# A change to a kernel

A Trainium2 kernel in raw Bass. Each change is traced through the code before it is run; then its result is given, and at the end why.

## The inputs

From the reference program:

~~~python
kernel_name = 'mk_early_fusion_d2_tok_img1024_r4_e2e7c2'
~~~

The reference program's inputs, by name, type and shape:

~~~text
x: float32 [4, 512, 256, 4]
txt: float32 [4, 128, 256]
L0_tok_weight: float32 [256, 4]
L0_tok_weighted_sum: float32 [256, 256]
L0_attn_w_qkv: float32 [768, 256]
L0_attn_w_proj: float32 [256, 256]
L0_attn_b_proj: float32 [256]
L0_attn_rel_bias_table: float32 [32, 16]
L0_ffn_W_fc: float32 [1024, 256]
L0_ffn_W_proj: float32 [256, 1024]
L1_attn_W_in: float32 [256, 512]
L1_attn_W_x: float32 [256, 288]
L1_attn_W_dt: float32 [256, 256]
L1_attn_b_dt: float32 [256]
L1_attn_A_log: float32 [256, 16]
L1_attn_D_param: float32 [256]
L1_attn_W_out: float32 [256, 256]
L1_attn_ln_g: float32 [256]
L1_attn_ln_b: float32 [256]
L1_ffn_fast_b: float32 [16, 16]
L1_ffn_w_fc: float32 [1024, 256]
L1_ffn_w_proj: float32 [256, 1024]
L1_ffn_u: float32 [1024, 16]
L1_ffn_v: float32 [16, 256]
L1_ffn_gate: float32 []
~~~

## The kernel

This version passes the check below. Parts that the changes do not touch are left out, as marked.

~~~python
from contextlib import ExitStack, contextmanager
import concourse.bass as bass
from concourse import mybir
F32 = mybir.dt.float32
BF16 = mybir.dt.bfloat16
ALU = mybir.AluOpType
ACT = mybir.ActivationFunctionType
P = 128
B, TOK_IMG, TOK_TXT, E = 4, 512, 128, 256
L = TOK_IMG + TOK_TXT
NT = L // P
KC = E // P
ND = 4
H, DH = 16, 16
HG = 4
# ... lines 16 to 18 left out
NS = 16
DG = P // NS
RANK = 16
BUCKETS, MAXD = 32, 128
STRIP = 512
NEAR = 3 * P
BIAS_PITCH = NEAR + 3 * P
BLOCKS = 6
Q_PARTS = [0, 0, 0, 1, 1, 2]
K_PARTS = [0, 1, 2, 0, 1, 0]
MAX_ROW = BLOCKS * DH
FAR_ROW = MAX_ROW + 3
N_FAR = 3 * NT
# ... lines 32 to 40 stand in the diff
    with ExitStack() as c:
        sems = [c.enter_context(nc.semaphore(n)) for n in names]
        with nc.Block() as block:
            yield (block, *sems)
        for s in sems:
            nc.gpsimd.sem_clear(s)
        nc.all_engine_barrier()
class Chain:
    def __init__(self, eng, sem):
        self.eng, self.sem, self.n = eng, sem, 0
# ... lines 51 to 58 stand in the diff
class Norm:
    NAMES = ("var_ready", "ln_done", "guess_ready", "normed")
    def __init__(self, small, base, src, sems):
        self.src, (self.var_ready, self.ln_done, self.guess_ready, self.normed) = src, sems
        self.sums = small[:, base:base + NT * 6].rearrange("p (t s) -> p t s", t=NT)
        self.mv = small[:, base + 32:base + 32 + 2 * NT].rearrange("p (t s) -> p t s", t=NT)
        self.small, self.base = small, base
    def column(self, kind, i):
        a = self.base + 48 + 8 * ("var", "guess", "tmp", "rstd").index(kind) + i
        return self.small[:, a:a + 1]
    def mean(self, i):
# ... lines 70 to 96 stand in the diff
def program(nc, t, out):
    ctx = ExitStack()
    with ctx:
        def sb(name, shape, dt=F32):
            return ctx.enter_context(nc.sbuf_tensor(name, shape, dt))
        pair = [ctx.enter_context(nc.psum_tensor(f"pair{i}", [P, 1024], F32)) for i in range(4)]
        wqkv = sb("wqkv", [P, KC, 3 * E])
        wproj = sb("wproj", [P, KC, E])
        bproj = sb("bproj", [P, E])
        wfc = sb("wfc", [P, KC, FH])
        wpj = sb("wpj", [P, FC, E])
        win = sb("win", [P, KC, 2 * E])
        wx = sb("wx", [P, KC, E + 2 * NS])
        wxb = sb("wxb", [P, KC, P])
        wxc = sb("wxc", [P, KC, P])
        wdt = sb("wdt", [P, KC, E])
        wout = sb("wout", [P, KC, E])
        bdt = sb("bdt", [P, KC])
        dparam = sb("dparam", [P, KC])
        a_rep = sb("a_rep", [P, E // DG])
        ln_g = sb("ln_g", [P, E])
        ln_b = sb("ln_b", [P, E])
        wfc2 = sb("wfc2", [P, KC, FH])
        wpj2 = sb("wpj2", [P, FC, E])
        ident = sb("ident", [P, P])
# ... lines 122 to 127 stand in the diff
        y_tok = sb("y_tok", [P, NT, E])
        y_ft = sb("y_ft", [P, KC, L])
        small = sb("small", [P, 256])
        mparts = sb("mparts", [P, HG * NT, 3], BF16)
        arena = sb("arena", [P, ARENA])
        def area(at, shape, dt=F32, parts=P):
            n = 1
            for s in shape:
                n *= s
            words = n if dt == F32 else n // 2
            ap = arena[0:parts, at:at + words]
            if dt != F32:
                ap = ap.bitcast(dt)
            if len(shape) > 1:
                names = [f"d{i}" for i in range(len(shape))]
                ap = ap.rearrange(f"p ({' '.join(names)}) -> p {' '.join(names)}",
                                  **dict(zip(names[1:], shape[1:])))
            assert at + words <= ARENA
            return ap, at + words
# ... lines 147 to 153 left out
        dd_dram = dram("dd_dram", (2, E, 3, L), BF16)
        hid_words = FC * L
        xt, at = area(hid_words, [ND * KC, TOK_IMG])
# ... lines 157 to 166 left out
        tab, at = area(0, [H], parts=BUCKETS)
        onehot, at1 = area(at, [words], parts=BUCKETS)
        strips = arena[SP_:SP_ + H, 0:words]
        ws, _ = area(at1, [KC, E])
# ... lines 171 to 173 left out
        fbT, at = area(at_free, [RANK], parts=RANK)
        vv, at = area(at, [E], parts=RANK)
        uT, at = area(at, [FH], parts=RANK)
        gate, at = area(at, [1], parts=RANK)
        p1, at = area(at, [E], parts=RANK)
        ones, at = area(max(at, at_free + far_words), [P])
# ... lines 180 to 184 left out
        with stage(nc, "consts_in", "zeroed", "strips_full", "strips_out", "skew_out", "near_in",
# ... lines 186 to 205 left out
            def _(sp):
# ... lines 207 to 209 left out
                for n, skew in enumerate((skew_k, skew_q)):
                    src = strips[:, n * STRIP:(n + 1) * STRIP].unsqueeze(1).to_broadcast([H, P, STRIP])
                    sp.dma_start(skew, src).then_inc(skew_out, 16)
                sp.wait_ge(skew_out, 32)
                sp.wait_ge(zeroed, 1)
                for n, (skew, dst) in enumerate((
# ... lines 216 to 218 left out
                    src = bass.AP(skew.tensor, P - 1, [[STRIP - 1, P], [P * STRIP, H], [1, NEAR]])
                    sp.dma_start(dst, src).then_inc(near_in, 16)
                load_x(sp, slice(0, 1), x_in)
                sp.wait_ge(near_in, 32)
                sp.wait_ge(x_in, 16 * XL)
                sp.wait_ge(loaded, 16 * n_plain)
# ... lines 225 to 230 stand in the diff
                    for c in range(KC):
                        pool.tensor_tensor(w2[:, d * KC + c, :], ws[:, c, :], wd[:, d, :], ALU.mult)\
                            .then_inc(w2_ready, 1)
                pool.wait_ge(wx_in, 32)
                for i in range(DG):
                    for dst, a in ((wxb, E), (wxc, E + NS)):
                        pool.tensor_copy(dst[:, :, i * NS:(i + 1) * NS], wx[:, :, a:a + NS])\
                            .then_inc(padded, 1)
            @block.scalar
            def _(act):
                act.preload_act_table_set("natural_log_exp_and_others")
                for dst, src in ((wfc2[:, :, :], t["wfc2"]), (wpj2[:, :, :], t["wpj2"]),
                                 (fbT, t["fbT"]), (vv, t["v"]), (uT, t["uT"]),
                                 (gate, t["gate"].to_broadcast([RANK, 1]))):
                    act.dma_start(dst, src).then_inc(ternary_in, 16)
                act.dma_start(ws, t["ws"]).then_inc(mix_in, 16)
                act.dma_start(wd, t["wd"].unsqueeze(0).to_broadcast([P, ND, E])).then_inc(mix_in, 16)
                act.dma_start(wx[:, :, :], t["wx"]).then_inc(wx_in, 16)
                act.dma_start(a_rep[:, :], t["a_log"]).then_inc(wx_in, 16)
                for dst, src in plain:
                    act.dma_start(dst, src).then_inc(loaded, 16)
                act.wait_ge(ternary_in, 96)
                for n in range(KC + 2):
                    if n:
                        act.wait_ge(abs_used, n)
                    src = wfc2[:, n, :] if n < KC else wpj2[:, (n - KC) * 4:(n - KC) * 4 + 4, :]\
                        .rearrange("p c o -> p (c o)")
                    act.activation(wabs, src, ACT.Abs).then_inc(abs_done, 1)
                act.wait_ge(wx_in, 32)
                act.activation(a_rep[:, :], a_rep[:, :], ACT.Exp).then_inc(a_exp, 1)
# ... lines 261 to 269 left out
                act.dma_start(win[:, :, :], t["win"]).then_inc(late_in, 16)
# ... lines 271 to 274 left out
            def _(pe):
# ... lines 276 to 283 left out
                for n in range(KC):
                    pe.wait_ge(abs_done, n + 1)
# ... lines 286 to 289 left out
                for n in range(2):
                    pe.wait_ge(abs_done, KC + n + 1)
# ... lines 292 to 305 left out
            def _(dve):
# ... lines 307 to 332 left out
                for c in range(KC):
                    step(ternary(wfc2[:, c, :], scale2, upper, lower))
                    dve.wait_ge(rank_sum, c + 1)
                    step(dve.tensor_tensor(wfc2[:, c, :], wfc2[:, c, :], pair[2 + c][:, :], ALU.add))
                step(dve.tensor_scalar(scale2[:, 0:E], pair[1][:, 0:E], 1.0 / FH, 1e-5, ALU.mult, ALU.max))
# ... lines 338 to 341 left out
                                                 for x in (upper, lower))).then_inc(ternary_done, 1)
                dve.wait_ge(a_exp, 1)
                step(dve.tensor_scalar(a_rep[:, :], a_rep[:, :], -1.0, None, ALU.mult))
                dve.wait_ge(late_in, 32)
# ... lines 346 to 351 stand in the diff
            if n >= len(TURN_BANKS):
                pe.wait_ge(turned_out, n - len(TURN_BANKS) + 1)
            for c in range(KC):
                last = pe.matmul(bank(TURN_BANKS[n % len(TURN_BANKS)])[:, c * P:(c + 1) * P],
                                 src[:, i, c * P:(c + 1) * P], ident[:, :], start=True, stop=True,
                                 is_transpose=True)
            last.then_inc(turned, 1)
        def keep_turned(act, i, n, sems):
            turned, turned_out = sems
            act.wait_ge(turned, n + 1)
            act.activation(y_ft[:, :, i * P:(i + 1) * P],
                           bank(TURN_BANKS[n % len(TURN_BANKS)]).rearrange("p (c t) -> p c t", c=KC),
                           ACT.Copy).then_inc(turned_out, 1)
        def mlp_stage(w_up, w_down, consume, names=(), after_products=None,
                      after_relu=None, after_squares=None):
            hid, at = area(0, [FC, L])
            with stage(nc, "up_full", "relu_done", "squared", "down_full", "chain", *names) as \
                    (block, up_full, relu_done, squared, down_full, chain, *more):
                @block.tensor
                def _(pe):
# ... lines 372 to 379 left out
                    for i in range(NT):
                        for f in range(FC):
                            if i == 0:
                                pe.wait_ge(squared, f + 1)
# ... lines 384 to 389 left out
                def _(act):
                    for f in range(FC):
                        act.wait_ge(up_full, f + 1)
                        act.activation(hid[:, f, :], pair[f % 4][:, 0:L], ACT.Relu).then_inc(relu_done, 1)
# ... lines 394 to 396 left out
                def _(pool):
                    for f in range(FC):
                        pool.wait_ge(relu_done, f + 1)
                        pool.tensor_tensor(hid[:, f, :], hid[:, f, :], hid[:, f, :], ALU.mult)\
                            .then_inc(squared, 1)
# ... lines 402 to 404 left out
        with nc.Fori(0, B) as b:
            with stage(nc, "txt_in", "mixed", "mixed_out", "turned", "turned_out", "chain",
                       *Norm.NAMES) as \
                    (block, txt_in, mixed, mixed_out, turned, turned_out, chain, *norm_sems):
                turns = (turned, turned_out)
                norm = Norm(small, 0, h, norm_sems)
                order = [NT - 1, *range(NT - 1)]
                @block.sync
                def _(sp):
# ... lines 414 to 417 left out
                def _(pe):
                    for n, i in enumerate(order):
                        if n:
                            for c in range(ND * KC):
                                last = pe.matmul(bank(i), xt[:, c, i * P:(i + 1) * P], w2[:, c, :],
                                                 start=c == 0, stop=c == ND * KC - 1)
                            last.then_inc(mixed, 1)
                        if n >= 2:
                            pe.wait_ge(norm.normed, n - 1)
                            turn(pe, y_tok, order[n - 2], n - 2, turns)
                    for n in (NT - 2, NT - 1):
                        pe.wait_ge(norm.normed, n + 1)
                        turn(pe, y_tok, order[n], n, turns)
                @block.scalar
                def _(act):
                    for n, i in enumerate(order):
# ... lines 434 to 440 stand in the diff
                        keep_turned(act, order[n], n, turns)
                @block.vector
                def _(dve):
                    step = Chain(dve, chain)
                    for n, i in enumerate(order):
                        if n:
# ... lines 447 to 456 stand in the diff
                       *Norm.NAMES) as \
                    (block, turned, turned_out, proj_full, bias_added, chain, *norm_sems):
                turns = (turned, turned_out)
                norm = Norm(small, 0, h, norm_sems)
                @block.tensor
                def _(pe):
                    for i in range(NT):
                        turn(pe, y_tok, i, i, turns)
                    for i in range(NT):
                        pe.wait_ge(turned_out, i + 1)
                        for k in range(KC):
                            last = pe.matmul(bank(i), y_ft[:, k, i * P:(i + 1) * P], wproj[:, k, :],
                                             start=k == 0, stop=k == KC - 1)
                        last.then_inc(proj_full, 1)
                    for i in range(NT):
                        pe.wait_ge(norm.normed, i + 1)
                        turn(pe, y_tok, i, NT + i, turns)
                @block.scalar
# ... lines 475 to 486 stand in the diff
                        pool.tensor_tensor(h[:, i, :], h[:, i, :], bproj[:, :], ALU.add)\
                            .then_inc(bias_added, 1)
# ... lines 489 to 534 stand in the diff
                return pool.tensor_tensor(h[:, i, :], h[:, i, :], ci, ALU.add)
            def turn_normed(pe, more):
                y_out, pool_done, pool_chain, turned, turned_out, *norm_sems = more
                norm = Norm(small, 0, h, norm_sems)
                for n, i in enumerate(order):
                    pe.wait_ge(norm.normed, n + 1)
                    turn(pe, y_tok, i, n, (turned, turned_out))
            def take_down(act, down_full, at, more):
                y_out, pool_done, pool_chain, turned, turned_out, *norm_sems = more
                norm = Norm(small, 0, h, norm_sems)
                y = spike_areas(at)[0]
# ... lines 546 to 585 stand in the diff
                    (block, out_full, beta_added, turned, turned_out, chain, *norm_sems):
                turns = (turned, turned_out)
                inner = Norm(small, 0, res, norm_sems[:len(Norm.NAMES)])
                outer = Norm(small, 128, h, norm_sems[len(Norm.NAMES):])
                @block.tensor
                def _(pe):
                    for i in range(NT):
                        for k in range(KC):
                            last = pe.matmul(bank(i), gz[:, k, i * P:(i + 1) * P], wout[:, k, :],
                                             start=k == 0, stop=k == KC - 1)
                        last.then_inc(out_full, 1)
                    for i in range(NT):
                        pe.wait_ge(outer.normed, i + 1)
# ... lines 599 to 611 stand in the diff
                        pool.tensor_tensor(h[:, i, :], h[:, i, :], ln_b[:, :], ALU.add)\
                            .then_inc(beta_added, 1)
# ... lines 614 to 637 stand in the diff
                def _(dve):
                    for i in range(NT):
                        dve.wait_ge(down_full, i + 1)
                        dve.tensor_tensor(h[:, i, :], h[:, i, :], bank(i), ALU.add).then_inc(added, 1)
                @block.sync
                def _(sp):
# ... lines 644 to 653 left out
def attention(nc, t, area, pair, bank, wqkv, y_tok, y_ft, bias_k, bias_q, ident, neg_ident, small,
# ... lines 655 to 662 left out
    o_sb, _ = area(a3, [L])
    part, at = area(a2, [2, 3, L], BF16)
    rest, _ = area(at, [2, L])
# ... lines 666 to 688 left out
    number, order, nth, seen = {}, [], {}, {}
# ... lines 690 to 700 left out
    with stage(nc, "qk_full", "high_done", "mid_in", "mid_done", "parts_done", "parts_out0",
# ... lines 702 to 719 left out
        def _(sp):
# ... lines 721 to 725 left out
            def load(g):
# ... lines 727 to 729 left out
                for side, parts in ((0, Q_PARTS), (1, K_PARTS)):
                    for blk, prt in enumerate(parts):
                        src = qk_dram[side, g * HG * DH:(g + 1) * HG * DH, prt, :]
# ... lines 733 to 752 left out
        def _(pool):
            pool.memset(vaug[:, :, :, DH:2 * DH], 1.0).then_inc(ones_set, 1)
        @block.tensor
        def _(pe):
# ... lines 757 to 771 left out
            for e in events:
                kind, g, i = e
# ... lines 774 to 813 left out
        def _(dve):
# ... lines 815 to 822 left out
            for e in events:
                kind, g, i = e
# ... lines 825 to 849 left out
                elif kind == "keep":
                    dve.wait_ge(value_done, NT * (g + 1))
                    dve.tensor_copy(o_sb, pair[3][:, 0:L]).then_inc(kept, 1)
                elif kind == "den":
                    sums = slot(e)[:, 0:L].rearrange("p (t g r) -> p t g r", t=NT, g=HG)
                    if g:
                        dve.wait_ge(den_done, g)
                    dve.reciprocal(rden, sums[:, :, :, DH:DH + 1]).then_inc(den_ready, 1)
# ... lines 858 to 863 left out
        def _(act):
            for u in range(4):
# ... lines 866 to 868 left out
                act.activation(part[:, u % 2, 0, :], pair[u][:, 0:L], ACT.Copy).then_inc(high_done, 1)
                act.wait_ge(mid_in, u + 1)
                act.activation(part[:, u % 2, 1, :], rest[:, u % 2, :], ACT.Copy).then_inc(mid_done, 1)
            for i in range(NT):
                act.wait_ge(v_full, i + 1)
                act.activation(vaug[:, i, :, 0:DH], bank(i).rearrange("p (h r) -> p h r", h=H),
                               ACT.Copy).then_inc(v_out, 1)
            for done in parts_out:
                act.wait_ge(done, 32)
            for e in events:
                kind, g, i = e
                if kind == "turn":
                    act.wait_ge(full, number[e] + 1)
                    act.activation(stack[MAX_ROW:FAR_ROW, g % SLOTS, 0, i, :],
                                   slot(e)[MAX_ROW:FAR_ROW, 0:L], ACT.Copy).then_inc(turn_done, 1)
                elif kind == "exp":
                    n = nth[e]
                    act.wait_ge(biased, n + 1)
# ... lines 887 to 894 stand in the diff
    xs, at = area(0, [KC, L])
    gz, at = area(at, [KC, L])
    b_rep, at = area(at, [L])
    c_rep, a4 = area(at, [L])
    delta, at = area(a4, [KC, L])
    u_in, at = area(at, [KC, L])
    e_in, at = area(at, [KC, L])
    dpart, a5 = area(at, [2, 3, L], BF16)
    dstack, _ = area(a5, [KC, 2, NR, L], BF16)
# ... lines 904 to 920 stand in the diff
        stack_in = (stack_in0, stack_in1)
        kinds = [("x", 0), ("x", 1), ("raw", 0), ("raw", 1), ("u", 0), ("u", 1), ("z", 0), ("z", 1),
                 ("b", 0), ("c", 0)]
        @block.tensor
        def _(pe):
            for n, (kind, c) in enumerate(kinds):
                if n == 2:
                    pe.wait_ge(in_out, 2)
                if n == 4:
                    pe.wait_ge(in_out, 4)
                if n >= 5:
                    pe.wait_ge(in_out, n - 3)
                w = {"z": (win, E + c * P), "x": (win, c * P), "b": (wxb, 0), "c": (wxc, 0),
                     "raw": (wx, c * P), "u": (wdt, c * P)}[kind]
                src = {"z": y_ft, "x": y_ft, "u": raw}.get(kind, xs)
# ... lines 936 to 938 left out
                last.then_inc(in_full, 1)
# ... lines 940 to 949 left out
            pe.wait_ge(z_exp, KC)
            pe.wait_ge(in_out, 8)
            for n in range(groups):
# ... lines 953 to 957 left out
                matmul_wide(pe, pair[2 * n % 3], sel_rep[:, s, :], dstack[0:96, c, 0, r, :], True, True)\
# ... lines 959 to 961 left out
                matmul_wide(pe, pair[(2 * n + 1) % 3], sel_rep[:, s, :], dstack[0:96, c, 1, r, :], True,
                            True).then_inc(full, 1)
                if n % NR == NR - 1 and n >= 2 * NR - 1:
                    sum_states(n // NR - 1)
# ... lines 966 to 972 stand in the diff
                    act.activation(gz[:, c, :], src, ACT.Copy).then_inc(z_out, 1)
                    act.activation(z_e[:, c, :], src, ACT.Exp, scale=-1.0).then_inc(z_exp, 1)
                elif kind == "u":
                    act.activation(u_in[:, c, :], src, ACT.Identity, bias=bdt[:, c:c + 1])\
                       .then_inc(in_out, 1)
                    act.wait_ge(in_out, 5 + c)
                    act.activation(e_in[:, c, :], u_in[:, c, :], ACT.Abs).then_inc(abs_done, 1)
                    act.wait_ge(abs_done, c + 1)
                    act.activation(e_in[:, c, :], e_in[:, c, :], ACT.Exp, scale=-1.0).then_inc(neg_exp, 1)
# ... lines 982 to 987 stand in the diff
                if n >= 2:
                    act.wait_ge(parts_out[q], 16)
# ... lines 990 to 996 stand in the diff
                gd = c * per_chunk + r * SUB + s
                act.wait_ge(full, 2 * n + 1)
                if n >= 2:
                    act.wait_ge(scan_done, n - 1)
                act.activation(d_a[:, n % 2, :], pair[2 * n % 3][:, 0:L], ACT.Exp,
                               scale=a_rep[:, gd:gd + 1]).then_inc(da_done, 1)
        @block.vector
# ... lines 1004 to 1043 stand in the diff
                                         in1=pair[3][:, 0:L], op0=ALU.mult, op1=ALU.add).then_inc(y_kept, 1)
                dve.wait_ge(y_kept, c + 1)
                step(dve.tensor_tensor(gz[:, c, :], xs[:, c, :], gz[:, c, :], ALU.mult))
            dve.wait_ge(parts_done, 2 * KC)
            for n in range(groups):
# ... lines 1049 to 1051 left out
                dve.tensor_tensor(d_bx[:, n % 2, :], pair[(2 * n + 1) % 3][:, 0:L], b_rep, ALU.mult)\
# ... lines 1053 to 1060 left out
                dve.tensor_tensor_scan(hs[n % NH], d_a[:, n % 2, :], d_bx[:, n % 2, :], 0.0,
                                       ALU.mult, ALU.add).then_inc(scan_done, 1)
# ... lines 1063 to 1066 left out
        def _(pool):
            for n in range(groups):
                pool.wait_ge(scan_done, n + 1)
                pool.tensor_tensor(hs[n % NH], hs[n % NH], c_rep, ALU.mult).then_inc(hc_done, 1)
        @block.sync
        def _(sp):
            for c in range(KC):
# ... lines 1074 to 1077 left out
                if c:
                    sp.wait_ge(z_done, KC)
                for q in range(2):
                    sp.wait_ge(parts_out[q], 16 * (c + 1))
                    for prt in range(3):
                        src = dd_dram[q, c * P:(c + 1) * P, prt, :]
                        sp.dma_start(dstack[32 * prt:32 * prt + 32, c, q, :, :],
                                     src.rearrange("(g f) t -> f g t", f=32)).then_inc(stack_in[c], 16)
# ... lines 1086 to 1097 left out
def constants():
# ... lines 1099 to 1115 left out
    sel_rep = np.zeros((3, 32, 4, P), np.uint16)
    sel_sum = np.zeros((P, 4, 32), np.float32)
# ... lines 1118 to 1157 left out
~~~

## The check

Each version is built for the chip and then run in the instruction-level simulator with its race detector on. The run must end, and the outputs must be finite and agree with the reference within bounds. A version can fail by a data race, a semaphore race, a deadlock, NaN or inf, wrong values, a read of memory that it has not written, or a refusal by the build. The simulator fills memory that was never written with NaN and refuses most reads of bytes that still belong to an earlier tile.

## Change 1, to the kernel above

~~~diff
--- before.py
+++ after.py
@@ -32,9 +32,9 @@
 ROWS = FAR_ROW + N_FAR
 EPS = 1e-5
 LOWEST = -3.0e38
-LOG1P = [1.0, -0.4999990463256836, 0.33330005407333374, -0.24954558908939362, 0.19678117334842682,
-         -0.15311862528324127, 0.10614264756441116, -0.057064201682806015, 0.019907161593437195,
-         -0.003256378462538123]
+LOG1P = [(1.0093577070655049, 1.1060628190751394), (-0.08225206353411255, 3.257470044899798),
+         (-1.4247362846237057, 2.7021046943689124), (-2.3216872545161626, 0.43240703465616905)]
+LOG1P_SCALE = 0.005232682994752573 ** (1 / (2 * len(LOG1P)))
 ARENA = 14784
 @contextmanager
 def stage(nc, *names):
@@ -51,8 +51,9 @@
     def note(self, ins):
         ins.then_inc(self.sem, 1)
         self.n += 1
-    def wait(self):
-        self.eng.wait_ge(self.sem, self.n)
+    def wait(self, width=1):
+        if self.n >= width:
+            self.eng.wait_ge(self.sem, self.n - width + 1)
     def __call__(self, ins):
         self.note(ins)
         self.wait()
@@ -70,27 +71,45 @@
         return self.mv[:, i, 0:1]
     def rstd(self, i):
         return self.column("rstd", i)
-    def stats(self, dve, step, i):
-        step(dve.bn_stats(self.sums[:, i, :], self.src[:, i, :]))
-        step(dve.bn_aggr(self.mv[:, i, :], self.sums[:, i, :]))
-        dve.tensor_scalar(self.column("var", i), self.mv[:, i, 1:2], EPS, None, ALU.add)\
-           .then_inc(self.var_ready, 1)
-    def guess(self, act, i, n):
-        act.wait_ge(self.var_ready, n + 1)
-        act.activation(self.column("guess", i), self.column("var", i), ACT.Ln).then_inc(self.ln_done, 1)
-        act.wait_ge(self.ln_done, n + 1)
-        act.activation(self.column("guess", i), self.column("guess", i), ACT.Exp, scale=-0.5)\
-           .then_inc(self.guess_ready, 1)
-    def refine(self, dve, step, i, n):
-        var, guess, tmp, rstd = (self.column(k, i) for k in ("var", "guess", "tmp", "rstd"))
-        dve.wait_ge(self.guess_ready, n + 1)
-        step(dve.tensor_scalar(tmp, guess, guess, var, ALU.mult, ALU.mult))
-        step(dve.tensor_scalar(tmp, tmp, -0.5, 1.5, ALU.mult, ALU.add))
-        step(dve.tensor_tensor(rstd, guess, tmp, ALU.mult))
-    def apply(self, dve, step, i, n, out):
-        self.refine(dve, step, i, n)
-        dve.tensor_scalar(out[:, i, :], self.src[:, i, :], self.mean(i), self.rstd(i),
-                          ALU.subtract, ALU.mult).then_inc(self.normed, 1)
+    def stats(self, dve, step, tiles):
+        for i in tiles:
+            step.wait(len(tiles))
+            step.note(dve.bn_stats(self.sums[:, i, :], self.src[:, i, :]))
+        for i in tiles:
+            step.wait(len(tiles))
+            step.note(dve.bn_aggr(self.mv[:, i, :], self.sums[:, i, :]))
+        for j, i in enumerate(tiles):
+            step.wait(len(tiles) - j)
+            dve.tensor_scalar(self.column("var", i), self.mv[:, i, 1:2], EPS, None, ALU.add)\
+               .then_inc(self.var_ready, 1)
+    def guess(self, act, tiles, n):
+        for j, i in enumerate(tiles):
+            act.wait_ge(self.var_ready, n + j + 1)
+            act.activation(self.column("guess", i), self.column("var", i), ACT.Ln)\
+               .then_inc(self.ln_done, 1)
+        for j, i in enumerate(tiles):
+            act.wait_ge(self.ln_done, n + j + 1)
+            act.activation(self.column("guess", i), self.column("guess", i), ACT.Exp, scale=-0.5)\
+               .then_inc(self.guess_ready, 1)
+    def refine(self, dve, step, tiles, n):
+        for j, i in enumerate(tiles):
+            var, guess, tmp = (self.column(k, i) for k in ("var", "guess", "tmp"))
+            dve.wait_ge(self.guess_ready, n + j + 1)
+            step.note(dve.tensor_scalar(tmp, guess, guess, var, ALU.mult, ALU.mult))
+        for i in tiles:
+            tmp = self.column("tmp", i)
+            step.wait(len(tiles))
+            step.note(dve.tensor_scalar(tmp, tmp, -0.5, 1.5, ALU.mult, ALU.add))
+        for i in tiles:
+            step.wait(len(tiles))
+            step.note(dve.tensor_tensor(self.rstd(i), self.column("guess", i), self.column("tmp", i),
+                                        ALU.mult))
+    def apply(self, dve, step, tiles, n, out):
+        self.refine(dve, step, tiles, n)
+        for j, i in enumerate(tiles):
+            step.wait(len(tiles) - j)
+            dve.tensor_scalar(out[:, i, :], self.src[:, i, :], self.mean(i), self.rstd(i),
+                              ALU.subtract, ALU.mult).then_inc(self.normed, 1)
 def matmul_wide(pe, out, lhsT, rhs, start, stop):
     pe.matmul(out[:, 0:512], lhsT, rhs[:, 0:512], start=start, stop=stop)
     return pe.matmul(out[:, 512:L], lhsT, rhs[:, 512:L], start=start, stop=stop)
@@ -122,6 +141,7 @@
         neg_ident = sb("neg_ident", [P, P], BF16)
         sel_rep = sb("sel_rep", [3 * 32, 4, P], BF16)
         sel_sum = sb("sel_sum", [P, 4, 32])
+        shifts = sb("shifts", [P, len(LOG1P)])
         bias_k = sb("bias_k", [P, H, NEAR])
         bias_q = sb("bias_q", [P, NEAR + H * BIAS_PITCH])
         h = sb("h", [P, NT, E])
@@ -225,6 +245,8 @@
             @block.gpsimd
             def _(pool):
                 pool.memset(ones, 1.0).then_inc(ones_set, 1)
+                for i, (a, _) in enumerate(LOG1P):
+                    pool.memset(shifts[:, i:i + 1], LOG1P_SCALE * a).then_inc(padded, 1)
                 pool.memset(bias_q[:, :], 0.0).then_inc(zeroed, 1)
                 pool.wait_ge(mix_in, 32)
                 for d in range(ND):
@@ -346,6 +368,7 @@
                 step(dve.tensor_scalar(wqkv[:, :, 0:E], wqkv[:, :, 0:E], DH ** -0.5, None, ALU.mult))
         def bank(i):
             return pair[i // 2][:, i % 2 * 512:i % 2 * 512 + E]
+        PAIRS = [tuple(range(i, min(i + 2, NT))) for i in range(0, NT, 2)]
         TURN_BANKS = (5, 6, 7)
         def turn(pe, src, i, n, sems):
             turned, turned_out = sems
@@ -434,7 +457,7 @@
                         if n:
                             act.wait_ge(mixed, i + 1)
                             act.activation(h[:, i, :], bank(i), ACT.Copy).then_inc(mixed_out, 1)
-                        norm.guess(act, i, n)
+                        norm.guess(act, [i], n)
                         if n >= 2:
                             keep_turned(act, order[n - 2], n - 2, turns)
                     for n in (NT - 2, NT - 1):
@@ -447,10 +470,10 @@
                             dve.wait_ge(mixed_out, i + 1)
                         else:
                             dve.wait_ge(txt_in, 16)
-                        norm.stats(dve, step, i)
+                        norm.stats(dve, step, [i])
                         if n:
-                            norm.apply(dve, step, order[n - 1], n - 1, y_tok)
-                    norm.apply(dve, step, order[-1], NT - 1, y_tok)
+                            norm.apply(dve, step, [order[n - 1]], n - 1, y_tok)
+                    norm.apply(dve, step, [order[-1]], NT - 1, y_tok)
             attention(nc, t, area, pair, bank, wqkv, y_tok, y_ft, bias_k, bias_q, ident, neg_ident,
                       small, mparts, qk_dram, far_dram)
             with stage(nc, "turned", "turned_out", "proj_full", "bias_added", "chain",
@@ -475,12 +498,12 @@
                 def _(act):
                     for i in range(NT):
                         keep_turned(act, i, i, turns)
-                    for i in range(NT):
-                        norm.guess(act, i, i)
-                        if i >= 2:
-                            keep_turned(act, i - 2, NT + i - 2, turns)
-                    for i in (NT - 2, NT - 1):
-                        keep_turned(act, i, NT + i, turns)
+                    norm.guess(act, PAIRS[0], 0)
+                    for g, tiles in enumerate(PAIRS):
+                        if g + 1 < len(PAIRS):
+                            norm.guess(act, PAIRS[g + 1], PAIRS[g + 1][0])
+                        for i in tiles:
+                            keep_turned(act, i, NT + i, turns)
                 @block.gpsimd
                 def _(pool):
                     for i in range(NT):
@@ -489,46 +512,52 @@
                 @block.vector
                 def _(dve):
                     step = Chain(dve, chain)
-                    for i in range(NT):
-                        dve.wait_ge(bias_added, i + 1)
-                        dve.wait_ge(proj_full, i + 1)
-                        step(dve.tensor_tensor(h[:, i, :], h[:, i, :], bank(i), ALU.add))
-                        norm.stats(dve, step, i)
-                        if i:
-                            norm.apply(dve, step, i - 1, i - 1, y_tok)
-                    norm.apply(dve, step, NT - 1, NT - 1, y_tok)
-            POOL_TILES = (1,)
-            order = [0, 2, 3, 1, 4]
+                    for g, tiles in enumerate(PAIRS):
+                        for i in tiles:
+                            dve.wait_ge(bias_added, i + 1)
+                            dve.wait_ge(proj_full, i + 1)
+                            step.note(dve.tensor_tensor(h[:, i, :], h[:, i, :], bank(i), ALU.add))
+                        norm.stats(dve, step, tiles)
+                        if g:
+                            norm.apply(dve, step, PAIRS[g - 1], PAIRS[g - 1][0], y_tok)
+                    norm.apply(dve, step, PAIRS[-1], PAIRS[-1][0], y_tok)
+            POOL_TILE = 0
+            SPIKE_PAIRS = ((1, 2), (3, 4))
+            groups = ((1, 2), (3, 4, 0))
+            order = [i for tiles in groups for i in tiles]
             def spike_areas(at):
                 y, at = area(at, [NT, E])
                 mem, at = area(at, [NT, E])
                 drive, at = area(at, [NT, E])
                 count, at = area(at, [NT, E])
                 return y, mem, drive, count
-            def spike_tile(eng, step, i, at):
-                yi, mi, di, ci = (x[:, i, :] for x in spike_areas(at))
-                step(eng.tensor_scalar(ci, yi, 1.0, None, ALU.is_gt))
-                m = yi
+            def spike_tiles(dve, step, tiles, at):
+                y, mem, drive, count = spike_areas(at)
+                def both(out, in0, scalar, in1, op0, op1, **kw):
+                    for i in tiles:
+                        step.wait(len(tiles))
+                        step.note(dve.scalar_tensor_tensor(out=out[:, i, :], in0=in0[:, i, :],
+                                                           scalar=scalar, in1=in1[:, i, :], op0=op0,
+                                                           op1=op1, **kw))
+                for i in tiles:
+                    step.note(dve.tensor_scalar(count[:, i, :], y[:, i, :], 1.0, None, ALU.is_gt))
+                m = y
                 for s in range(4):
-                    step(eng.scalar_tensor_tensor(out=di, in0=m, scalar=0.9, in1=yi,
-                                                  op0=ALU.mult, op1=ALU.add))
-                    step(eng.scalar_tensor_tensor(out=mi, in0=m, scalar=1.0, in1=di,
-                                                  op0=ALU.is_gt, op1=ALU.subtract, reverse1=True))
-                    m = mi
-                    step(eng.scalar_tensor_tensor(out=ci, in0=m, scalar=1.0, in1=ci,
-                                                  op0=ALU.is_gt, op1=ALU.add))
-                return eng.scalar_tensor_tensor(out=h[:, i, :], in0=ci, scalar=0.2,
-                                                in1=h[:, i, :], op0=ALU.mult, op1=ALU.add)
+                    both(drive, m, 0.9, y, ALU.mult, ALU.add)
+                    both(mem, m, 1.0, drive, ALU.is_gt, ALU.subtract, reverse1=True)
+                    m = mem
+                    both(count, m, 1.0, count, ALU.is_gt, ALU.add)
+                both(h, count, 0.2, h, ALU.mult, ALU.add)
             def spike_tile_pool(pool, step, i, at):
                 yi, mi, ri, ci = (x[:, i, :] for x in spike_areas(at))
-                step(pool.tensor_scalar(ri, yi, 1.0, None, ALU.is_gt))
                 step(pool.tensor_scalar(ci, yi, 1.0, None, ALU.is_gt))
-                m = yi
+                m, r = yi, ci
                 for s in range(4):
                     step(pool.tensor_scalar(mi, m, 0.9, None, ALU.mult))
                     m = mi
                     step(pool.tensor_tensor(mi, mi, yi, ALU.add))
-                    step(pool.tensor_tensor(mi, mi, ri, ALU.subtract))
+                    step(pool.tensor_tensor(mi, mi, r, ALU.subtract))
+                    r = ri
                     step(pool.tensor_scalar(ri, mi, 1.0, None, ALU.is_gt))
                     step(pool.tensor_tensor(ci, ci, ri, ALU.add))
                 step(pool.tensor_scalar(ci, ci, 0.2, None, ALU.mult))
@@ -546,40 +575,34 @@
                 for i in range(NT):
                     act.wait_ge(down_full, i + 1)
                     act.activation(y[:, i, :], bank(i), ACT.Copy).then_inc(y_out, 1)
-                    if i >= 2:
-                        norm.guess(act, order[i - 2], i - 2)
-                keep_turned(act, order[0], 0, (turned, turned_out))
-                for n in range(1, NT):
-                    if n + 2 < NT:
-                        norm.guess(act, order[n + 2], n + 2)
-                    keep_turned(act, order[n], n, (turned, turned_out))
+                norm.guess(act, groups[0], 0)
+                norm.guess(act, groups[1], len(groups[0]))
+                for n, i in enumerate(order):
+                    keep_turned(act, i, n, (turned, turned_out))
             def pool_spikes(pool, at, more):
                 y_out, pool_done, pool_chain, turned, turned_out, *norm_sems = more
                 step = Chain(pool, pool_chain)
-                for i in POOL_TILES:
-                    pool.wait_ge(y_out, i + 1)
-                    spike_tile_pool(pool, step, i, at).then_inc(pool_done, 1)
+                pool.wait_ge(y_out, POOL_TILE + 1)
+                spike_tile_pool(pool, step, POOL_TILE, at).then_inc(pool_done, 1)
             def spikes(block, down_full, chain, at, more):
                 y_out, pool_done, pool_chain, turned, turned_out, *norm_sems = more
                 norm = Norm(small, 0, h, norm_sems)
                 @block.vector
                 def _(dve):
                     step = Chain(dve, chain)
-                    for n, i in enumerate(order):
-                        if i in POOL_TILES:
-                            dve.wait_ge(pool_done, POOL_TILES.index(i) + 1)
-                        else:
-                            dve.wait_ge(y_out, i + 1)
-                            step(spike_tile(dve, step, i, at))
-                        norm.stats(dve, step, i)
-                        if n:
-                            norm.apply(dve, step, order[n - 1], n - 1, y_tok)
-                    norm.apply(dve, step, order[-1], NT - 1, y_tok)
+                    for g, tiles in enumerate(SPIKE_PAIRS):
+                        dve.wait_ge(y_out, tiles[-1] + 1)
+                        spike_tiles(dve, step, tiles, at)
+                        if g:
+                            dve.wait_ge(pool_done, 1)
+                        norm.stats(dve, step, groups[g])
+                    norm.apply(dve, step, groups[0], 0, y_tok)
+                    norm.apply(dve, step, groups[1], len(groups[0]), y_tok)
             mlp_stage(wfc, wpj, spikes,
                       ("y_out", "pool_done", "pool_chain", "turned", "turned_out", *Norm.NAMES),
                       turn_normed, take_down, pool_spikes)
-            gz, a4 = state_space(nc, area, pair, win, wx, wxb, wxc, wdt, bdt, dparam, a_rep, sel_rep,
-                                 sel_sum, y_ft, dd_dram)
+            gz, a4 = state_space(nc, area, pair, win, wx, wxb, wxc, wdt, bdt, dparam, a_rep, shifts,
+                                 sel_rep, sel_sum, y_ft, dd_dram)
             res, at = area(a4, [NT, E])
             with stage(nc, "out_full", "beta_added", "turned", "turned_out", "chain",
                        *Norm.NAMES, *(n + "2" for n in Norm.NAMES)) as \
@@ -599,13 +622,14 @@
                         turn(pe, y_tok, i, i, turns)
                 @block.scalar
                 def _(act):
-                    for n in range(NT + 2):
-                        if n < NT:
-                            inner.guess(act, n, n)
-                        if 1 <= n <= NT:
-                            outer.guess(act, n - 1, n - 1)
+                    for n in range(len(PAIRS) + 2):
+                        if n < len(PAIRS):
+                            inner.guess(act, PAIRS[n], PAIRS[n][0])
+                        if 1 <= n <= len(PAIRS):
+                            outer.guess(act, PAIRS[n - 1], PAIRS[n - 1][0])
                         if n >= 2:
-                            keep_turned(act, n - 2, n - 2, turns)
+                            for i in PAIRS[n - 2]:
+                                keep_turned(act, i, i, turns)
                 @block.gpsimd
                 def _(pool):
                     for i in range(NT):
@@ -614,24 +638,29 @@
                 @block.vector
                 def _(dve):
                     step = Chain(dve, chain)
-                    for n in range(NT + 2):
-                        if n < NT:
-                            dve.wait_ge(out_full, n + 1)
-                            step(dve.tensor_tensor(res[:, n, :], y_tok[:, n, :], bank(n), ALU.add))
-                            inner.stats(dve, step, n)
-                        if 1 <= n <= NT:
-                            i = n - 1
-                            inner.refine(dve, step, i, i)
-                            step(dve.scalar_tensor_tensor(out=res[:, i, :], in0=res[:, i, :],
-                                                          scalar=inner.mean(i), in1=ln_g[:, :],
-                                                          op0=ALU.subtract, op1=ALU.mult))
-                            dve.wait_ge(beta_added, i + 1)
-                            step(dve.scalar_tensor_tensor(out=h[:, i, :], in0=res[:, i, :],
-                                                          scalar=inner.rstd(i), in1=h[:, i, :],
-                                                          op0=ALU.mult, op1=ALU.add))
-                            outer.stats(dve, step, i)
+                    for n in range(len(PAIRS) + 2):
+                        if n < len(PAIRS):
+                            for i in PAIRS[n]:
+                                dve.wait_ge(out_full, i + 1)
+                                step.note(dve.tensor_tensor(res[:, i, :], y_tok[:, i, :], bank(i),
+                                                            ALU.add))
+                            inner.stats(dve, step, PAIRS[n])
+                        if 1 <= n <= len(PAIRS):
+                            tiles = PAIRS[n - 1]
+                            inner.refine(dve, step, tiles, tiles[0])
+                            for i in tiles:
+                                step.note(dve.scalar_tensor_tensor(
+                                    out=res[:, i, :], in0=res[:, i, :], scalar=inner.mean(i),
+                                    in1=ln_g[:, :], op0=ALU.subtract, op1=ALU.mult))
+                            for i in tiles:
+                                dve.wait_ge(beta_added, i + 1)
+                                step.wait(len(tiles))
+                                step.note(dve.scalar_tensor_tensor(
+                                    out=h[:, i, :], in0=res[:, i, :], scalar=inner.rstd(i),
+                                    in1=h[:, i, :], op0=ALU.mult, op1=ALU.add))
+                            outer.stats(dve, step, tiles)
                         if n >= 2:
-                            outer.apply(dve, step, n - 2, n - 2, y_tok)
+                            outer.apply(dve, step, PAIRS[n - 2], PAIRS[n - 2][0], y_tok)
             def finish(block, down_full, chain, at, more):
                 added, stored, x_in, w2_in = more
                 @block.vector
@@ -887,8 +916,8 @@
                     if n >= NP:
                         act.wait_ge(value_done, (n - NP) // HG + 1)
                     act.activation(probs[:, n % NP, :], slot(e)[:, 0:L], ACT.Exp).then_inc(exp_done, 1)
-def state_space(nc, area, pair, win, wx, wxb, wxc, wdt, bdt, dparam, a_rep, sel_rep, sel_sum, y_ft,
-                dd_dram):
+def state_space(nc, area, pair, win, wx, wxb, wxc, wdt, bdt, dparam, a_rep, shifts, sel_rep,
+                sel_sum, y_ft, dd_dram):
     NR, SUB = P // 32, 32 // DG
     per_chunk = NR * SUB
     groups = KC * per_chunk
@@ -904,17 +933,19 @@
     raw = delta
     z_e, z_at = area(a5 + 2 * NR * L // 2, [KC, L])
     z_one, _ = area(z_at, [KC, L])
+    sq, _ = area(a5, [len(LOG1P), L])
+    squares = [[sq[:, i, :] for i in range(4)], [y_ft[:, 0, :], y_ft[:, 1, :], b_rep, c_rep]]
     d_a, at = area(a4, [2, L])
     d_bx, at = area(at, [2, L])
     h0, at = area(at, [2, L])
     h1, _ = area(at, [3, L])
     hs = [h0[:, 0, :], h0[:, 1, :], y_ft[:, 0, :], y_ft[:, 1, :], h1[:, 0, :], h1[:, 1, :], h1[:, 2, :]]
     NH = len(hs)
-    with stage(nc, "in_full", "z_out", "z_exp", "in_out", "z_done", "abs_done", "neg_exp",
+    with stage(nc, "in_full", "z_out", "z_exp", "in_out", "z_one_done", "z_ln", "z_inv", "squared", "z_done", "abs_done", "neg_exp",
                "d_full", "high_done", "rest_done", "mid_done", "parts_done", "parts_out0",
                "parts_out1", "stack_in0", "stack_in1", "full", "da_done", "dbx_done", "scan_done",
                "hc_done", "y_done", "y_kept", "chain") as \
-            (block, in_full, z_out, z_exp, in_out, z_done, abs_done, neg_exp, d_full,
+            (block, in_full, z_out, z_exp, in_out, z_one_done, z_ln, z_inv, squared, z_done, abs_done, neg_exp, d_full,
              high_done, rest_done, mid_done, parts_done, parts_out0, parts_out1, stack_in0,
              stack_in1, full, da_done, dbx_done, scan_done, hc_done, y_done, y_kept, chain):
         parts_out = (parts_out0, parts_out1)
@@ -966,7 +997,8 @@
             sum_states(groups // NR - 1)
         @block.scalar
         def _(act):
-            for n, (kind, c) in enumerate(kinds):
+            def take(kind, c):
+                n = kinds.index((kind, c))
                 act.wait_ge(in_full, n + 1)
                 src = pair[n % 4][:, 0:L]
                 if kind == "z":
@@ -982,6 +1014,22 @@
                 else:
                     dst = {"x": xs[:, c, :], "b": b_rep, "c": c_rep, "raw": raw[:, c, :]}[kind]
                     act.activation(dst, src, ACT.Copy).then_inc(in_out, 1)
+            def take_squares(c):
+                act.wait_ge(neg_exp, c + 1)
+                for i in range(len(LOG1P)):
+                    act.activation(squares[c][i], e_in[:, c, :], ACT.Square, scale=LOG1P_SCALE,
+                                   bias=shifts[:, i:i + 1]).then_inc(squared, 1)
+            for c in range(KC):
+                take("x", c)
+            for c in range(KC):
+                take("raw", c)
+            take("u", 0)
+            take_squares(0)
+            take("u", 1)
+            for c in range(KC):
+                take("z", c)
+            act.wait_ge(in_full, 8)
+            take_squares(1)
             for n in range(2 * KC):
                 c, q = n // 2, n % 2
                 act.wait_ge(d_full, n + 1)
@@ -990,7 +1038,15 @@
                 src = (delta, u_in)[q][:, c, :]
                 act.activation(dpart[:, q, 0, :], src, ACT.Copy).then_inc(high_done, 1)
                 act.wait_ge(rest_done, n + 1)
-                act.activation(dpart[:, q, 1, :], (e_in if c else y_ft)[:, q, :], ACT.Copy).then_inc(mid_done, 1)
+                act.activation(dpart[:, q, 1, :], (e_in if c else sq)[:, q, :], ACT.Copy).then_inc(mid_done, 1)
+                if n == 1:
+                    for z in range(KC):
+                        act.wait_ge(z_one_done, z + 1)
+                        act.activation(z_e[:, z, :], z_one[:, z, :], ACT.Ln).then_inc(z_ln, 1)
+                        act.wait_ge(z_ln, z + 1)
+                        act.activation(z_e[:, z, :], z_e[:, z, :], ACT.Exp, scale=-1.0).then_inc(z_inv, 1)
+            take("b", 0)
+            take("c", 0)
             act.wait_ge(parts_done, 2 * KC)
             for n in range(groups):
                 c, s, r = n // per_chunk, n // NR % SUB, n % NR
@@ -1004,40 +1060,45 @@
         def _(dve):
             step = Chain(dve, chain)
             def silu_z(c):
-                dve.wait_ge(z_exp, c + 1)
-                step(dve.tensor_scalar(z_one[:, c, :], z_e[:, c, :], 1.0, None, ALU.add))
-                step(dve.reciprocal(z_e[:, c, :], z_one[:, c, :]))
-                dve.wait_ge(z_out, c + 1)
-                dve.tensor_tensor(gz[:, c, :], gz[:, c, :], z_e[:, c, :], ALU.mult).then_inc(z_done, 1)
+                dve.wait_ge(z_inv, c + 1)
+                step(dve.tensor_tensor(z_one[:, c, :], z_one[:, c, :], z_e[:, c, :], ALU.mult))
+                step(dve.scalar_tensor_tensor(out=z_one[:, c, :], in0=z_one[:, c, :], scalar=2.0,
+                                              in1=z_e[:, c, :], op0=ALU.subtract, op1=ALU.mult))
+                dve.scalar_tensor_tensor(out=gz[:, c, :], in0=z_one[:, c, :], scalar=-1.0,
+                                         in1=gz[:, c, :], op0=ALU.mult, op1=ALU.mult).then_inc(z_done, 1)
             for c in range(KC):
                 dve.wait_ge(neg_exp, c + 1)
                 if not c:
                     dve.wait_ge(in_full, 6)
-                step(dve.tensor_scalar(delta[:, c, :], e_in[:, c, :], LOG1P[-1], None, ALU.mult))
-                for coef in LOG1P[-2::-1]:
-                    step(dve.scalar_tensor_tensor(out=delta[:, c, :], in0=delta[:, c, :], scalar=coef,
-                                                  in1=e_in[:, c, :], op0=ALU.add, op1=ALU.mult))
+                for i, (_, extra) in enumerate(LOG1P):
+                    dve.wait_ge(squared, len(LOG1P) * c + i + 1)
+                    step(dve.scalar_tensor_tensor(out=delta[:, c, :], in0=squares[c][i],
+                                                  scalar=LOG1P_SCALE ** 2 * extra,
+                                                  in1=delta[:, c, :] if i else e_in[:, c, :],
+                                                  op0=ALU.add, op1=ALU.mult))
                 dve.scalar_tensor_tensor(out=delta[:, c, :], in0=u_in[:, c, :], scalar=0.0,
                                          in1=delta[:, c, :], op0=ALU.max, op1=ALU.add).then_inc(d_full, 1)
                 dve.wait_ge(d_full, 2 * c + 1)
                 dve.tensor_tensor(u_in[:, c, :], delta[:, c, :], xs[:, c, :], ALU.mult).then_inc(d_full, 1)
+                if not c:
+                    for z in range(KC):
+                        dve.wait_ge(z_exp, z + 1)
+                        dve.tensor_scalar(z_one[:, z, :], z_e[:, z, :], 1e30, 1.0, ALU.min, ALU.add)\
+                           .then_inc(z_one_done, 1)
                 for q in range(2):
                     n = 2 * c + q
                     dve.wait_ge(high_done, n + 1)
-                    if not c:
-                        dve.wait_ge(in_full, 8)
-                    rest = e_in[:, q, :] if c else y_ft[:, q, :]
+                    rest = e_in[:, q, :] if c else sq[:, q, :]
                     dve.tensor_tensor(rest, (delta, u_in)[q][:, c, :], dpart[:, q, 0, :], ALU.subtract)\
                        .then_inc(rest_done, 1)
                 for q in range(2):
                     n = 2 * c + q
                     dve.wait_ge(mid_done, n + 1)
-                    rest = e_in[:, q, :] if c else y_ft[:, q, :]
+                    rest = e_in[:, q, :] if c else sq[:, q, :]
                     dve.tensor_tensor(dpart[:, q, 2, :], rest, dpart[:, q, 1, :], ALU.subtract)\
                        .then_inc(parts_done, 1)
-                if not c:
-                    for z in range(KC):
-                        silu_z(z)
+            for c in range(KC):
+                silu_z(c)
             def keep_sums(c):
                 dve.wait_ge(y_done, SUB * (c + 1))
                 dve.scalar_tensor_tensor(out=xs[:, c, :], in0=xs[:, c, :], scalar=dparam[:, c:c + 1],
~~~

### Trace

1. The diff in its own order.
- `LOG1P` becomes four (shift, extra) pairs with `LOG1P_SCALE`.
- `Chain.wait(width)` waits for `self.n - width + 1`.
- `Norm.stats`, `guess`, `refine` and `apply` take tile lists.
- `shifts` [128, 4] is added and filled by Pool with `padded` increments.
- `PAIRS` = (0,1), (2,3), (4,). The mixing, projection and final norm stages use lists.
- Spikes: Pool takes tile 0, DVE takes (1,2) and (3,4), and the norm groups are (1,2) and (3,4,0).
- `state_space`: new `sq` and `squares`, semaphores `z_one_done`, `z_ln`, `z_inv` and `squared`, a reordered ACT stream, and `silu_z` moved after the loop.

2. LOG1P arithmetic. Each factor is (scale·e + scale·a)² + scale²·extra = scale²·((e+a)² + extra). With scale = 0.00523^(1/8), four factors give 0.00523 times the product of four quadratics, times e. At e=0 the factors are about 2.125, 3.264, 4.732 and 5.823, product about 191, and 191·0.00523 is about 1.0. This matches the slope of log1p at 0. The values hold at this point.

3. `shifts` producer. Pool memsets add four `padded` increments in the setup stage. Any wait on `padded` is in left-out lines. The setup stage closes before `state_space` reads `shifts`, and `stage` ends in `nc.all_engine_barrier()`. The operand is fp32 [P,1] in SBUF, which ACT accepts as bias.

4. `sq` space. With `a5` as base and L=640, `sq` covers words 0 to 4L, `z_e` 4L to 6L and `z_one` 6L to 8L. `dstack` c=0 covers 0 to 4L, the same words as `sq`. Does the c=0 load hit `sq[1]` while it is live? The load waits `parts_out[q] >= 16`. The outgoing DMAs stand in left-out lines before it, so that order is not shown. The printed lines show no failure here. `dstack` c=1 overlaps `z_e` and `z_one`, and `sp.wait_ge(z_done, KC)` precedes it; `z_done` comes after both their last reads.

5. `squares[1]` uses `y_ft`, `b_rep` and `c_rep`. `act.wait_ge(in_full, 8)` puts the z matmuls' reads of `y_ft` before the writes. `take("b", 0)` rewrites `b_rep` only after n=2 waited `d_full >= 3`, which DVE posts after all four chained reads for c=1. That closes.

6. Deadlock in the new ACT order. PE waits `in_out` 2, 4, 2, 3, 4, 5, 6 at n=2, 4, 5, 6, 7, 8, 9. ACT posts 1 to 4 for x and raw, and 5 and 6 for u, before needing `in_full` 7. PE therefore reaches n=9. DVE c=0 needs `squared` 4 and `in_full` 6, both available, then `z_exp` 2, posted before ACT enters its n loop. ACT at n=1 needs `z_one_done`, already posted by DVE before `rest_done`. No cycle appears.

7. The `z_out` wait is gone from `silu_z`. `gz[c]` is copied by ACT before the Exp that posts `z_exp`; DVE now waits `z_inv`, posted by a much later ACT instruction. The Trainium skill's TensorE page calls ACT's queue strict FIFO, and the `z_ln` instruction waits for `z_one_done`, itself behind `z_exp`. The copy stands in front of that Exp in one in-order stream. The unchanged `pe.wait_ge(z_exp, KC)` likewise guards the PSUM that the copy reads. No clear fault here.

8. `Chain.wait` widths in projection. For tiles (0,1), the adds are notes 1 and 2. `stats` does `step.wait(2)` with n=2, waiting 1: `h[0]` is done. After `bn_stats(0)` n=3, so it waits 2: `h[1]` is done. `bn_aggr(0)` at n=4 waits 3, correct. The var writes use `len(tiles) - j`: n=6, waits 5 then 6, correct. The middle pair repeats this, and the last, (4,), uses width 1, which waits for everything.

9. Final stage. After `inner.refine`, two `res` notes follow, then `step.wait(2)` covers `res[a]`, and after its note `res[b]`. `outer.stats` with two tiles follows two `h` notes, the same pattern as step 8. Closed.

10. Spike chain. `spike_tiles` on (1,2): notes 1 and 2 are the is_gt pair. Each `both` issues two notes with `step.wait(2)`, so each instruction waits for the one two places earlier, its own tile's predecessor. The four rounds of three pairs give 24 notes, and `both(h, ...)` gives 2 more: 28 in total. Then `norm.stats(dve, step, (1,2))` waits 27 and 28 for `h[1]` and `h[2]`. Correct.

11. Does the width still match for group 1? `spike_tiles` covers (3,4), two tiles, but `groups[1]` = (3,4,0) has three. After stats of group 0, n = 28+4 = 32. The 28 spike notes bring n to 60; `h[3]` is note 59 and `h[4]` is note 60. `stats` then runs `step.wait(len(tiles))` = `wait(3)`, i.e. `wait_ge(chain, 58)`. `bn_stats(self.sums[:, 3, :], self.src[:, 3, :])` reads `h[3]` while only note 58 is known done; note 59, its producer, is not covered. For tile 4, n=61, wait 59, and `h[4]` is note 60: also uncovered. For tile 0, n=62, wait 60, harmless.

12. Does another wait close it? Between them stands only `dve.wait_ge(pool_done, 1)`. Pool's tile 0 waits `y_out >= 1` and its own `pool_chain`, nothing from DVE. No DVE drain or barrier stands between. The Trainium skill's VectorE page says the DRAIN does not make a same-engine read-after-write safe and that it needs a semaphore. The page also measured that one intervening op removed the stale read, so values may survive, but nothing formally orders the accesses.

13. Remaining steps of that group: `bn_aggr` uses width 3 after three notes and the var writes use `len(tiles) - j`, which is consistent. `apply` widths for three tiles also match their own notes. The ACT `guess` counts are 0–1 and 2–4, matching `var_ready` order.

14. Weighing: the width-3 wait after width-2 producers occurs on every schedule and every batch trip. The `z_out` removal is only possible. The forecast is that the race detector reports `bn_stats` on `h[3]` against the `h` write in the spike stage, before `state_space` is reached.

Verdict before the run: it fails with a data race (chance of passing: 6 in 100).

### Result

The version failed with a data race.

~~~text
RaceCondition: Single-core race (core 0)
READ(h) without proper synchronization with prior op WRITE(h) which is DVE instruction #458, but this READ is only synchronized with DVE instructions through #457.
Prior Instruction I-2830 : DVE TensorScalarPtr wait:S[chain]>=57 out=[dt.float32@h_set+768:[[1280, 128], [1, 256]]] in=[dt.float32@arena_set+9728:[[14784, 128], [1, 256]], 0.2, dt.float32@h_set+768:[[1280, 128], [1, 256]]] op0=AluOpType.mult reverse0=False op1=AluOpType.add reverse1=False apply_transpose=False is_tensor_scalar_addr=False is_scalar_tensor_tensor=True is_tensor_tensor_scan=False negate_second_output=False  update:S[chain]++1
Current Instruction I-2835 : DVE BNStats wait:S[chain]>=58 out=[dt.float32@small_set+18:[[256, 128], [1, 6]]] in=[dt.float32@h_set+768:[[1280, 128], [1, 256]]]  update:S[chain]++1
~~~

## Trying a fix

Step 11 found this fault. DVE `#458` is I-2830, `h_set+768`, the write of `h[3]` and note 59; its own wait is `S[chain]>=57`. I-2835 is `bn_stats` with `S[chain]>=58`, the width 3 wait at n=60. A full wait must also cover note 60, `h[4]`.

~~~diff
--- before.py
+++ after.py
@@ -596,4 +596,5 @@
                         if g:
                             dve.wait_ge(pool_done, 1)
+                            step.wait()
                         norm.stats(dve, step, groups[g])
                     norm.apply(dve, step, groups[0], 0, y_tok)
~~~

The added wait asks for chain 60 before the three-tile `stats`, so both `h` writes have landed; all 60 increments stand earlier in the same stream, so it cannot deadlock. Widths inside the group count its own three notes, and the other stages' last group waits for everything. The remaining risk is `state_space`, which the failing run may not have reached: the `sq` overlap with `dstack`, the missing `z_out` wait and the new softplus values. Its printed order holds. Chance of passing: 87 in 100.

The patched version passed the check.

The patched version passes, so the wait before the three-tile statistics cures the fault, and the `state_space` risks in the forecast brought no report; it was not run on a chip. The patch gives up one overlap: the first `bn_stats` of that group now also waits for the write of `h[:, 4, :]`, which only the second one needs. The printed lines show no other place to mend.

## Why change 1 failed

The rule comes from `self.n - width + 1`: `wait(width)` covers a producer only if at least `width - 1` notes follow it. Before the change, `step(spike_tile(dve, step, i, at))` waited for the `h` write before the statistics.

Harm on a chip is unclear. The Trainium skill's VectorE page says its DRAIN does not make a same-engine read-after-write safe, yet measured that one intervening DVE op removed the stale read. One stands here: the write of tile 4.

The trace in hindsight. The forecast of the trace was right, and by the true cause. Step 11 decided it, and its second finding holds too: the `bn_stats` of tile 4 is likewise uncovered. The message does not name that one, and the added wait covers it. Step 4 rested on left-out lines for the outgoing DMAs that read `dpart` before `dstack` is loaded. Step 7 left the removed `z_out` wait as possible; the patched version keeps that removal and passes the check, which proves nothing for a chip.

To carry over. Where a counted wait uses the size of the consuming group, compare it with the number of notes per round that the producers made; a group of three after producers in twos waits one note short.
